# Move degree scaling and output normalisation to the scalar engine, split the edge weights into bf16 parts, and reschedule the incidence work

A Trainium2 kernel in raw Bass, reviewed for correctness before it was run.

## The reference

~~~python
import numpy as np
import jax
import jax.numpy as jnp
def _softmax(x, axis=-1):
    return jax.nn.softmax(x, axis=axis)
def _gelu(x):
    return jax.nn.gelu(x, approximate=True)
def _silu(x):
    return jax.nn.silu(x)
def _sigmoid(x):
    return jax.nn.sigmoid(x)
def _layernorm(x, axis=-1, eps=1e-05):
    m = jnp.mean(x, axis=axis, keepdims=True)
    v = jnp.var(x, axis=axis, keepdims=True)
    return (x - m) / jnp.sqrt(v + eps)
def _scatter_add(tgt, idx, src, axis=0):
    return tgt.at[idx].add(src)
def _segment_sum(src, seg, n):
    return jax.ops.segment_sum(src, seg, n)
kernel_name = 'mk_adj_resnorm_d1_adj_r2_60206b'
def setup_inputs(seed: int=0):
    np.random.seed(seed)
    _w = jnp.asarray
    def _rec_inputs():
        import jax
        import jax.numpy as jnp
        _gk = jax.random.key(seed)
        x = 7.22e-05 + 1 * jax.random.normal(jax.random.fold_in(_gk, 1), (128, 128, 256), jnp.float32)
        _a = jax.random.bernoulli(jax.random.fold_in(_gk, 2), 0.125, (128, 128, 128))
        _a = jnp.logical_or(_a, jnp.swapaxes(_a, -1, -2))
        _a = jnp.logical_or(_a, jnp.eye(128, dtype=bool))
        _af = _a.astype(jnp.float32)
        _af = _af * jax.random.uniform(jax.random.fold_in(_gk, 3), (128, 128, 128), jnp.float32, 0.05, 1)
        adj = _af
        return (x, adj)
    x, adj = _rec_inputs()
    def _L0_gnn_setup():
        import jax, jax.numpy as jnp
        import numpy as np
        EPS_LN = 1e-05
        def hypergraph_conv(x, adj, W, b):
            N, C, _ = adj.shape
            H = (adj != 0).astype(x.dtype)
            w = adj.reshape(N, -1)[:, :C]
            xw = jnp.einsum('ncd,hd->nch', x, W)
            Dn = jnp.einsum('nce,ne->nc', H, w)
            Dn = jnp.where(Dn > 0, 1.0 / Dn, 0.0)
            Be = H.sum(axis=1)
            Be = jnp.where(Be > 0, 1.0 / Be, 0.0)
            m = Be[:, :, None] * jnp.einsum('nce,nch->neh', H, xw)
            out = Dn[:, :, None] * jnp.einsum('nce,neh->nch', H, m)
            return out + b
        def layer_norm(x, g, b):
            mu = jnp.mean(x, axis=-1, keepdims=True)
            var = jnp.var(x, axis=-1, keepdims=True)
            return (x - mu) * jax.lax.rsqrt(var + EPS_LN) * g + b
        key = jax.random.key(seed)
        ks = jax.random.split(key, 4)
        N, C, Din, Dh, Dout = (16, 512, 256, 512, 256)
        x = jax.random.normal(ks[0], (N, C, Din), dtype=jnp.float32)
        adj = jax.random.uniform(ks[1], (N, C, C), dtype=jnp.float32, minval=0.1, maxval=1.0)
        W1 = jax.random.normal(ks[2], (Dh, Din), dtype=jnp.float32) * (1.0 / np.sqrt(Din))
        b1 = jnp.zeros((Dh,), dtype=jnp.float32)
        gamma = jnp.ones((Dh,), dtype=jnp.float32)
        beta = jnp.zeros((Dh,), dtype=jnp.float32)
        W2 = jax.random.normal(ks[3], (Dout, Dh), dtype=jnp.float32) * (1.0 / np.sqrt(Dh))
        b2 = jnp.zeros((Dout,), dtype=jnp.float32)
        return {'x': x, 'adj': adj, 'W1': W1, 'b1': b1, 'gamma': gamma, 'beta': beta, 'W2': W2, 'b2': b2}
    _L0_gnn_all = _L0_gnn_setup()
    _L0_gnn_in = {k: v for k, v in _L0_gnn_all.items() if k in ('W1', 'b1', 'gamma', 'beta', 'W2', 'b2')}
    del _L0_gnn_all
    return {'x': x, 'adj': adj, 'L0_gnn_W1': _L0_gnn_in['W1'], 'L0_gnn_b1': _L0_gnn_in['b1'], 'L0_gnn_gamma': _L0_gnn_in['gamma'], 'L0_gnn_beta': _L0_gnn_in['beta'], 'L0_gnn_W2': _L0_gnn_in['W2'], 'L0_gnn_b2': _L0_gnn_in['b2']}
def reference(x, adj, L0_gnn_W1, L0_gnn_b1, L0_gnn_gamma, L0_gnn_beta, L0_gnn_W2, L0_gnn_b2):
    import jax
    import jax.numpy as jnp
    def _L0_gnn_ref(x, adj, W1, b1, gamma, beta, W2, b2):
        import jax, jax.numpy as jnp
        import numpy as np
        EPS_LN = 1e-05
        def hypergraph_conv(x, adj, W, b):
            N, C, _ = adj.shape
            H = (adj != 0).astype(x.dtype)
            w = adj.reshape(N, -1)[:, :C]
            xw = jnp.einsum('ncd,hd->nch', x, W)
            Dn = jnp.einsum('nce,ne->nc', H, w)
            Dn = jnp.where(Dn > 0, 1.0 / Dn, 0.0)
            Be = H.sum(axis=1)
            Be = jnp.where(Be > 0, 1.0 / Be, 0.0)
            m = Be[:, :, None] * jnp.einsum('nce,nch->neh', H, xw)
            out = Dn[:, :, None] * jnp.einsum('nce,neh->nch', H, m)
            return out + b
        def layer_norm(x, g, b):
            mu = jnp.mean(x, axis=-1, keepdims=True)
            var = jnp.var(x, axis=-1, keepdims=True)
            return (x - mu) * jax.lax.rsqrt(var + EPS_LN) * g + b
        h = jax.nn.relu(hypergraph_conv(x, adj, W1, b1))
        h = layer_norm(h, gamma, beta)
        y = hypergraph_conv(h, adj, W2, b2)
        return y + x
    x = _layernorm(x + _L0_gnn_ref(x, adj, L0_gnn_W1, L0_gnn_b1, L0_gnn_gamma, L0_gnn_beta, L0_gnn_W2, L0_gnn_b2), axis=-1)
    return x
_drawn_inputs = setup_inputs
def setup_inputs(seed=0):
    import zlib
    import numpy as np
    out = dict(_drawn_inputs(seed))
    spreads = {'L0_gnn_b1': (0.0, 0.1),
     'L0_gnn_gamma': (1.0, 0.2),
     'L0_gnn_beta': (0.0, 0.1),
     'L0_gnn_b2': (0.0, 0.545)}
    factors = {}
    for name, (base, spread) in spreads.items():
        noise = np.random.default_rng([zlib.crc32(name.encode()), seed]).standard_normal(out[name].shape)
        drawn = base * np.exp(spread * noise) if base else spread * noise
        out[name] = jnp.asarray(drawn.astype(out[name].dtype))
    for name, factor in factors.items():
        out[name] = (out[name] * factor).astype(out[name].dtype)
    return out
~~~

## The kernel before

This version passed the check below.

~~~python
import concourse.bass as bass
from concourse import mybir
from contextlib import ExitStack
F32 = mybir.dt.float32
F32R = mybir.dt.float32r
BF16 = mybir.dt.bfloat16
ALU = mybir.AluOpType
ACT = mybir.ActivationFunctionType
AX = mybir.AxisListType
P = 128
LN_EPS = 1e-5
TINY = 1.1754944e-38
def hypergraph_block(nc, x, adj, w1, b1, gamma, beta, w2, b2, out):
    graphs, nodes, d_in = x.shape
    d_hid = w1.shape[0]
    assert nodes == P and d_in == w2.shape[0]
    DB = d_in // P
    HB = d_hid // P
    G4 = 512 // P
    GROUPS = graphs // G4
    PAIRS = GROUPS // 2
    ctx = ExitStack()
    with ctx:
        def sb(name, shape, dt=F32):
            return ctx.enter_context(nc.sbuf_tensor(name, shape, dt))
        def sem(name):
            return ctx.enter_context(nc.semaphore(name))
        ident = sb("ident", [P, P])
        ident_bf = sb("ident_bf", [P, P], BF16)
        ones_row = sb("ones_row", [1, P])
        ones_sq = sb("ones_sq", [P, P])
        ones_bf = sb("ones_bf", [P, 1], BF16)
        minus_half = sb("minus_half", [P, 2])
        eps = sb("eps", [P, 2])
        w1_rows = sb("w1_rows", [P, HB, d_in])
        w2_rows = sb("w2_rows", [P, DB, d_hid])
        w2_scaled = sb("w2_scaled", [P, DB, d_hid])
        w2_centred = sb("w2_centred", [P, DB, d_hid])
        w2_beta = sb("w2_beta", [P, DB, d_hid])
        gamma_row = sb("gamma_row", [1, d_hid])
        beta_row = sb("beta_row", [1, d_hid])
        b1_row = sb("b1_row", [1, d_hid])
        b2_row = sb("b2_row", [1, d_in])
        first_rows = sb("first_rows", [P, P])
        w2_sum = sb("w2_sum", [P, DB])
        w2_mean = sb("w2_mean", [P, DB])
        t_col = sb("t_col", [P, DB])
        t_wide = sb("t_wide", [P, DB, P])
        b1_col = sb("b1_col", [P, HB])
        b2_half = sb("b2_half", [P, 2, d_in])
        t_all = sb("t_all", [P, d_in])
        edge_w = sb("edge_w", [P, graphs])
        w1_hi = sb("w1_hi", [P, DB, d_hid], F32R)
        w1_lo = sb("w1_lo", [P, DB, d_hid], F32R)
        w2_hi = sb("w2_hi", [P, HB, d_in], F32R)
        w2_lo = sb("w2_lo", [P, HB, d_in], F32R)
        adj_sb = sb("adj_sb", [P, 2, G4, P])
        x_sb = sb("x_sb", [P, 2, G4, d_in])
        xb_sb = sb("xb_sb", [P, 2, G4, d_in])
        at_sb = sb("at_sb", [P, 2, G4, P])
        out_sb = sb("out_sb", [P, 2, G4, d_in])
        inc_bf = sb("inc_bf", [P, G4, P], BF16)
        inc_t = sb("inc_t", [P, G4, P])
        safe = sb("safe", [P, 2 * G4])
        inv = sb("inv", [P, 2 * G4])
        d_pos = sb("d_pos", [P, G4])
        d_inv = sb("d_inv", [P, G4])
        scaled = sb("scaled", [P, G4, P])
        scaled_t = sb("scaled_t", [P, G4, P])
        u_hi = sb("u_hi", [P, DB, G4 * P], F32R)
        u_lo = sb("u_lo", [P, DB, G4 * P], F32R)
        h_sb = sb("h_sb", [P, HB, G4 * P])
        h_hi = sb("h_hi", [P, HB, G4 * P], F32R)
        h_lo = sb("h_lo", [P, HB, G4 * P], F32R)
        v_sb = sb("v_sb", [P, G4, d_in])
        z_sb = sb("z_sb", [P, G4, d_in])
        h_stats = sb("h_stats", [P, G4, 6])
        h_mv = sb("h_mv", [P, G4, 2])
        h_var = sb("h_var", [P, G4])
        h_rstd = sb("h_rstd", [P, G4])
        z_stats = sb("z_stats", [P, G4, 6])
        z_mv = sb("z_mv", [P, G4, 2])
        z_var = sb("z_var", [P, G4])
        z_rstd = sb("z_rstd", [P, G4])
        bank = [ctx.enter_context(nc.psum_tensor(f"bank{i}", [P, 512], F32)) for i in range(8)]
        ps_hid = bank[0:2]
        ps_v = bank[2:4]
        ps_ht = bank[4:6]
        ps_adj = bank[6]
        ps_y = bank[7]
        rows_in = sem("rows_in")
        w_in = sem("w_in")
        adj_in = [sem(f"adj_in{p}") for p in range(2)]
        x_in = [sem(f"x_in{p}") for p in range(2)]
        stored = [sem(f"stored{p}") for p in range(2)]
        zeroed = sem("zeroed")
        consts = sem("consts")
        rows_spread = sem("rows_spread")
        w1_turned = sem("w1_turned")
        edge_turned = sem("edge_turned")
        w2_prep = sem("w2_prep")
        w2_turned = sem("w2_turned")
        t_spread = sem("t_spread")
        set_hi = sem("set_hi")
        set_up = sem("set_up")
        inc_turned = sem("inc_turned")
        sums_done = sem("sums_done")
        scaled_turned = sem("scaled_turned")
        at_done = sem("at_done")
        u_done = sem("u_done")
        hid_done = sem("hid_done")
        ht_done = sem("ht_done")
        v_done = sem("v_done")
        y_done = sem("y_done")
        inc_t_ready = sem("inc_t_ready")
        scaled_t_ready = sem("scaled_t_ready")
        at_ready = sem("at_ready")
        u_hi_ready = sem("u_hi_ready")
        h_hi_ready = sem("h_hi_ready")
        inc_ready = sem("inc_ready")
        sums_safe = sem("sums_safe")
        inv_ready = sem("inv_ready")
        d_inv_ready = sem("d_inv_ready")
        scaled_ready = sem("scaled_ready")
        u_lo_ready = sem("u_lo_ready")
        h_lo_ready = sem("h_lo_ready")
        h_stats_ready = sem("h_stats_ready")
        stats_seen = sem("stats_seen")
        h_mv_ready = sem("h_mv_ready")
        v_ready = sem("v_ready")
        z_ready = sem("z_ready")
        z_stats_ready = sem("z_stats_ready")
        z_mv_ready = sem("z_mv_ready")
        out_ready = sem("out_ready")
        xb_ready = sem("xb_ready")
        h_eps = sem("h_eps")
        h_rstd_ready = sem("h_rstd_ready")
        z_eps = sem("z_eps")
        z_rstd_ready = sem("z_rstd_ready")
        adj_dram = adj.rearrange("n i e -> i n e")
        x_dram = x.rearrange("n c d -> c n d")
        out_dram = out.rearrange("n c d -> c n d")
        def wait(eng, s, value):
            if not isinstance(value, int) or value > 0:
                eng.wait_ge(s, value)
        def grp(k, off):
            return 2 * k + off
        def graph0(k, off):
            return 2 * G4 * k + G4 * off
        def loads(k, off):
            return 16 * k + 16 * (off // 2 + 1)
        def over_groups(eng, iteration):
            iteration(0, 0, True, False)
            iteration(0, 1, False, False)
            with eng.Fori(1, PAIRS - 1) as k:
                for off in range(2):
                    iteration(k, off, False, False)
            iteration(PAIRS - 1, 0, False, False)
            iteration(PAIRS - 1, 1, False, True)
        block = ctx.enter_context(nc.Block())
        @block.sync
        def _(sp):
            def load_adj(k, off):
                sp.dma_start(adj_sb[:, off % 2], adj_dram[:, bass.ds(graph0(k, off), G4)]
                             ).then_inc(adj_in[off % 2], 16)
            def load_x(k, off):
                sp.dma_start(x_sb[:, off % 2], x_dram[:, bass.ds(graph0(k, off), G4)]
                             ).then_inc(x_in[off % 2], 16)
            def store(k, off):
                wait(sp, out_ready, G4 * (grp(k, off) + 1))
                sp.dma_start(out_dram[:, bass.ds(graph0(k, off), G4)], out_sb[:, off % 2]
                             ).then_inc(stored[off % 2], 16)
            load_adj(0, 0)
            sp.dma_start(gamma_row[:, :], gamma.rearrange("(a n) -> a n", a=1)).then_inc(rows_in, 16)
            sp.dma_start(beta_row[:, :], beta.rearrange("(a n) -> a n", a=1)).then_inc(rows_in, 16)
            sp.dma_start(b1_row[:, :], b1.rearrange("(a n) -> a n", a=1)).then_inc(rows_in, 16)
            sp.dma_start(b2_row[:, :], b2.rearrange("(a n) -> a n", a=1)).then_inc(rows_in, 16)
            sp.dma_start(first_rows[:, :], adj[:, 0, :]).then_inc(w_in, 16)
            sp.dma_start(w1_rows[:, :, :], w1.rearrange("(b p) d -> p b d", p=P)).then_inc(w_in, 16)
            sp.dma_start(w2_rows[:, :, :], w2.rearrange("(b p) h -> p b h", p=P)).then_inc(w_in, 16)
            load_x(0, 0)
            load_adj(0, 1)
            load_x(0, 1)
            def iteration(k, off, first, last):
                g = grp(k, off)
                if not (last or (off == 0 and isinstance(k, int) and k == PAIRS - 1)):
                    wait(sp, scaled_ready, g + 1)
                    load_adj(k, off + 2)
                    wait(sp, u_done, DB * (g + 1))
                    wait(sp, xb_ready, 2 * (g + 1))
                    load_x(k, off + 2)
                if not first:
                    store(k, off - 1)
            over_groups(sp, iteration)
            store(PAIRS - 1, 1)
            for p in range(2):
                sp.wait_ge(stored[p], 16 * PAIRS)
        @block.gpsimd
        def _(pool):
            nc.gpsimd.memset(ident[:, :], 0.0).then_inc(zeroed, 1)
            nc.gpsimd.memset(ident_bf[:, :], 0.0).then_inc(zeroed, 1)
            nc.gpsimd.memset(ones_row[:, :], 1.0)
            nc.gpsimd.memset(ones_sq[:, :], 1.0)
            nc.gpsimd.memset(ones_bf[:, :], 1.0)
            nc.gpsimd.memset(minus_half[:, :], -0.5)
            nc.gpsimd.memset(eps[:, :], LN_EPS)
            pool.wait_ge(zeroed, 2)
            for m in (ident, ident_bf):
                nc.gpsimd.affine_select(out=m[:, :], in_=m[:, :], compare_op=ALU.not_equal, fill=1.0,
                                        base=0, pattern=[[-1, P]], channel_multiplier=1).then_inc(consts, 1)
            def residual(k, off):
                g, p = grp(k, off), off % 2
                wait(pool, x_in[p], loads(k, off))
                wait(pool, z_ready, 2 * (g - 1))
                for q in range(2):
                    nc.gpsimd.tensor_tensor(xb_sb[:, p, 2 * q:2 * q + 2], x_sb[:, p, 2 * q:2 * q + 2],
                                            b2_half[:, :, :], ALU.add).then_inc(xb_ready, 1)
            def rstd(k, off, q, mv, mv_ready, var, eps_done, r, r_ready):
                n = 2 * grp(k, off) + q
                cols = slice(2 * q, 2 * q + 2)
                wait(pool, mv_ready, 2 * n + 2)
                nc.gpsimd.tensor_tensor(var[:, cols], mv[:, cols, 1], eps[:, :], ALU.add
                                        ).then_inc(eps_done, 1)
                wait(pool, eps_done, n + 1)
                nc.gpsimd.tensor_tensor(r[:, cols], var[:, cols], minus_half[:, :], ALU.pow
                                        ).then_inc(r_ready, 1)
            def h_scale(k, off, q):
                wait(pool, v_ready, G4 * (grp(k, off) - 1) + 2 * q + 2)
                rstd(k, off, q, h_mv, h_mv_ready, h_var, h_eps, h_rstd, h_rstd_ready)
            def z_scale(k, off, q):
                wait(pool, out_ready, G4 * (grp(k, off) - 1) + 2 * q + 2)
                rstd(k, off, q, z_mv, z_mv_ready, z_var, z_eps, z_rstd, z_rstd_ready)
            pool.wait_ge(set_up, 2)
            residual(0, 0)
            def iteration(k, off, first, last):
                if not first:
                    h_scale(k, off - 1, 1)
                    z_scale(k, off - 1, 0)
                    z_scale(k, off - 1, 1)
                if not last:
                    residual(k, off + 1)
                h_scale(k, off, 0)
            over_groups(pool, iteration)
            h_scale(PAIRS - 1, 1, 1)
            z_scale(PAIRS - 1, 1, 0)
            z_scale(PAIRS - 1, 1, 1)
        @block.scalar
        def _(act):
            def h_block(k, off, hb):
                g = grp(k, off)
                wait(act, hid_done, HB * g + hb + 1)
                if hb == 0:
                    wait(act, v_done, G4 * g)
                    wait(act, ht_done, G4 * g)
                    wait(act, h_lo_ready, HB * g)
                nc.scalar.activation(h_sb[:, hb], ps_hid[hb % 2][:, :], ACT.Relu, bias=b1_col[:, hb:hb + 1])
                nc.scalar.activation(h_hi[:, hb], ps_hid[hb % 2][:, :], ACT.Relu, bias=b1_col[:, hb:hb + 1]
                                     ).then_inc(h_hi_ready, 1)
            def copy_inc_t(k, off):
                g = grp(k, off)
                wait(act, inc_turned, g + 1)
                wait(act, at_done, g)
                nc.scalar.activation(inc_t[:, :, :], ps_adj[:, 0:256].bitcast(BF16), ACT.Copy
                                     ).then_inc(inc_t_ready, 1)
            def scale_t(k, off):
                g = grp(k, off)
                wait(act, scaled_turned, g + 1)
                wait(act, at_done, g)
                for j in range(G4):
                    nc.scalar.activation(scaled_t[:, j], ps_adj[:, j * P:(j + 1) * P], ACT.Copy,
                                         scale=inv[:, j:j + 1]).then_inc(scaled_t_ready, 1)
            def copy_at(k, off):
                g = grp(k, off)
                wait(act, at_done, g + 1)
                wait(act, y_done, 2 * (g - 1))
                nc.scalar.activation(at_sb[:, off % 2], ps_adj[:, :], ACT.Copy).then_inc(at_ready, 1)
            def u_high(k, off):
                g = grp(k, off)
                wait(act, hid_done, HB * g)
                for db in range(DB):
                    wait(act, u_done, DB * g + db + 1)
                    nc.scalar.activation(u_hi[:, db], ps_hid[db][:, :], ACT.Copy).then_inc(u_hi_ready, 1)
            act.wait_ge(edge_turned, 1)
            nc.scalar.activation(edge_w[:, :], bank[5][:, 0:graphs], ACT.Copy).then_inc(set_hi, 1)
            act.wait_ge(w1_turned, 1)
            for db in range(DB):
                nc.scalar.activation(w1_hi[:, db], bank[3 + db][:, :], ACT.Copy).then_inc(set_hi, 1)
            act.wait_ge(w2_turned, 1)
            for i in range(2):
                nc.scalar.activation(w2_hi[:, 2 * i:2 * i + 2], bank[i][:, :], ACT.Copy).then_inc(set_hi, 1)
            act.wait_ge(set_up, 3)
            copy_inc_t(0, 0)
            scale_t(0, 0)
            copy_at(0, 0)
            u_high(0, 0)
            def iteration(k, off, first, last):
                for hb in range(HB):
                    if hb == 3 and not last:
                        copy_inc_t(k, off + 1)
                    h_block(k, off, hb)
                if not last:
                    scale_t(k, off + 1)
                    copy_at(k, off + 1)
                    u_high(k, off + 1)
            over_groups(act, iteration)
        @block.vector
        def _(dve):
            def incidence(k, off):
                g, p = grp(k, off), off % 2
                wait(dve, adj_in[p], loads(k, off))
                wait(dve, inc_turned, g)
                wait(dve, sums_done, g)
                nc.vector.tensor_scalar(inc_bf[:, :, :], adj_sb[:, p], 0.0, None, ALU.not_equal
                                        ).then_inc(inc_ready, 1)
            def inverses(k, off):
                g, p = grp(k, off), off % 2
                wait(dve, sums_done, g + 1)
                wait(dve, scaled_t_ready, G4 * g)
                wait(dve, scaled_ready, g)
                nc.vector.tensor_scalar(safe[:, 0:G4], ps_adj[:, 0:G4], 1.0, None, ALU.max).then_inc(sums_safe, 1)
                nc.vector.tensor_scalar(safe[:, G4:2 * G4], ps_adj[:, G4:2 * G4], TINY, None, ALU.max
                                        ).then_inc(sums_safe, 1)
                nc.vector.tensor_scalar(d_pos[:, :], ps_adj[:, G4:2 * G4], 0.0, None, ALU.is_gt
                                        ).then_inc(sums_safe, 1)
                wait(dve, sums_safe, 3 * g + 3)
                nc.vector.reciprocal(inv[:, :], safe[:, :]).then_inc(inv_ready, 1)
                wait(dve, inv_ready, g + 1)
                nc.vector.tensor_tensor(d_inv[:, :], inv[:, G4:2 * G4], d_pos[:, :], ALU.mult
                                        ).then_inc(d_inv_ready, 1)
                wait(dve, d_inv_ready, g + 1)
                for j in range(G4):
                    last = nc.vector.tensor_scalar(scaled[:, j], adj_sb[:, p, j], 0.0, d_inv[:, j:j + 1],
                                                   ALU.not_equal, ALU.mult)
                last.then_inc(scaled_ready, 1)
            def u_low(k, off):
                g = grp(k, off)
                for db in range(DB):
                    wait(dve, u_hi_ready, DB * g + db + 1)
                    nc.vector.tensor_tensor(u_lo[:, db], ps_hid[db][:, :], u_hi[:, db].bitcast(F32),
                                            ALU.subtract).then_inc(u_lo_ready, 1)
            def h_low(k, off, hb):
                g = grp(k, off)
                wait(dve, h_hi_ready, HB * g + hb + 1)
                nc.vector.tensor_tensor(h_lo[:, hb], h_sb[:, hb], h_hi[:, hb].bitcast(F32),
                                        ALU.subtract).then_inc(h_lo_ready, 1)
            def h_variance(k, off, b):
                n = G4 * grp(k, off) + b
                wait(dve, ht_done, n + 1)
                wait(dve, h_rstd_ready, 2 * (grp(k, off) - 1) + b // 2 + 1)
                nc.vector.bn_stats(h_stats[:, b], ps_ht[b % 2][:, :]).then_inc(h_stats_ready, 1)
                wait(dve, h_stats_ready, n + 1)
                dve.sem_inc(stats_seen, 1)
                nc.vector.bn_aggr(h_mv[:, b], h_stats[:, b]).then_inc(h_mv_ready, 1)
            def v_rows(k, off, q):
                g = grp(k, off)
                wait(dve, h_rstd_ready, 2 * g + q + 1)
                wait(dve, v_done, G4 * g + 2 * q + 2)
                for b in (2 * q, 2 * q + 1):
                    nc.vector.scalar_tensor_tensor(v_sb[:, b], ps_v[q][:, (b % 2) * d_in:(b % 2 + 1) * d_in],
                                                   h_rstd[:, b:b + 1], t_all[:, :], ALU.mult, ALU.add
                                                   ).then_inc(v_ready, 1)
            def z_rows(k, off, q):
                g, p, n = grp(k, off), off % 2, 2 * grp(k, off) + q
                wait(dve, y_done, n + 1)
                wait(dve, xb_ready, n + 1)
                wait(dve, out_ready, G4 * (g - 1) + 2 * q + 2)
                nc.vector.scalar_tensor_tensor(z_sb[:, 2 * q:2 * q + 2].rearrange("p a d -> p (a d)"),
                                               xb_sb[:, p, 2 * q:2 * q + 2].rearrange("p a d -> p (a d)"),
                                               2.0, ps_y[:, :], ALU.mult, ALU.add).then_inc(z_ready, 1)
                wait(dve, z_ready, n + 1)
                for b in (2 * q, 2 * q + 1):
                    nc.vector.bn_stats(z_stats[:, b], z_sb[:, b]).then_inc(z_stats_ready, 1)
                for b in (2 * q, 2 * q + 1):
                    wait(dve, z_stats_ready, G4 * g + b + 1)
                    dve.sem_inc(stats_seen, 1)
                    nc.vector.bn_aggr(z_mv[:, b], z_stats[:, b]).then_inc(z_mv_ready, 1)
            def normalise(k, off, q):
                g, p = grp(k, off), off % 2
                wait(dve, z_rstd_ready, 2 * g + q + 1)
                wait(dve, stored[p], loads(k, off - 2))
                for b in (2 * q, 2 * q + 1):
                    nc.vector.tensor_scalar(out_sb[:, p, b], z_sb[:, b], z_mv[:, b, 0:1], z_rstd[:, b:b + 1],
                                            ALU.subtract, ALU.mult).then_inc(out_ready, 1)
            incidence(0, 0)
            dve.wait_ge(rows_spread, 1)
            for a in range(2):
                nc.vector.tensor_scalar(b2_half[:, a], bank[2][:, 0:d_in], 0.5, None, ALU.mult
                                        ).then_inc(set_up, 1)
            nc.vector.tensor_copy(b1_col[:, :], bank[2][:, d_in:d_in + HB]).then_inc(set_up, 1)
            dve.wait_ge(w_in, 48)
            for db in range(DB):
                nc.vector.tensor_tensor(w2_scaled[:, db], w2_rows[:, db], bank[0][:, :], ALU.mult
                                        ).then_inc(w2_prep, 1)
                nc.vector.tensor_tensor(w2_beta[:, db], w2_rows[:, db], bank[1][:, :], ALU.mult
                                        ).then_inc(w2_prep, 1)
            dve.wait_ge(w2_prep, 2 * DB)
            nc.vector.tensor_reduce(w2_sum[:, :], w2_scaled[:, :, :], AX.X, ALU.add).then_inc(w2_prep, 1)
            nc.vector.tensor_reduce(t_col[:, :], w2_beta[:, :, :], AX.X, ALU.add).then_inc(w2_prep, 1)
            dve.wait_ge(w2_prep, 2 * DB + 2)
            nc.vector.tensor_scalar(w2_mean[:, :], w2_sum[:, :], 1.0 / d_hid, None, ALU.mult).then_inc(w2_prep, 1)
            dve.wait_ge(consts, 2)
            for db in range(DB):
                nc.vector.tensor_scalar(t_wide[:, db], ones_sq[:, :], t_col[:, db:db + 1], None, ALU.mult
                                        ).then_inc(w2_prep, 1)
            dve.wait_ge(w2_prep, 3 * DB + 3)
            for db in range(DB):
                nc.vector.tensor_scalar(w2_centred[:, db], w2_scaled[:, db], w2_mean[:, db:db + 1], None,
                                        ALU.subtract).then_inc(w2_prep, 1)
            dve.wait_ge(set_hi, 1 + DB)
            for db in range(DB):
                nc.vector.tensor_tensor(w1_lo[:, db], bank[3 + db][:, :], w1_hi[:, db].bitcast(F32),
                                        ALU.subtract).then_inc(set_up, 1)
            dve.wait_ge(set_hi, 3 + DB)
            for i in range(2):
                nc.vector.tensor_tensor(w2_lo[:, 2 * i:2 * i + 2], bank[i][:, :],
                                        w2_hi[:, 2 * i:2 * i + 2].bitcast(F32), ALU.subtract).then_inc(set_up, 1)
            dve.wait_ge(t_spread, 1)
            nc.vector.tensor_copy(t_all[:, :], bank[7][:, 0:d_in]).then_inc(set_up, 1)
            dve.wait_ge(set_up, 6 + DB)
            inverses(0, 0)
            incidence(0, 1)
            u_low(0, 0)
            def iteration(k, off, first, last):
                if not first:
                    v_rows(k, off - 1, 1)
                wait(dve, v_done, G4 * grp(k, off))
                h_low(k, off, 0)
                if not first:
                    z_rows(k, off - 1, 0)
                h_low(k, off, 1)
                h_low(k, off, 2)
                if not last:
                    inverses(k, off + 1)
                h_low(k, off, 3)
                if not first:
                    z_rows(k, off - 1, 1)
                    normalise(k, off - 1, 0)
                if not (last or (off == 0 and isinstance(k, int) and k == PAIRS - 1)):
                    incidence(k, off + 2)
                h_variance(k, off, 0)
                if not first:
                    normalise(k, off - 1, 1)
                h_variance(k, off, 1)
                h_variance(k, off, 2)
                v_rows(k, off, 0)
                if not last:
                    u_low(k, off + 1)
                h_variance(k, off, 3)
            over_groups(dve, iteration)
            v_rows(PAIRS - 1, 1, 1)
            for q in range(2):
                z_rows(PAIRS - 1, 1, q)
            for q in range(2):
                normalise(PAIRS - 1, 1, q)
        @block.tensor
        def _(pe):
            def turn_incidence(k, off):
                g = grp(k, off)
                wait(pe, inc_ready, g + 1)
                wait(pe, at_ready, g)
                for j in range(G4):
                    last = nc.tensor.transpose(ps_adj[:, j * 64:(j + 1) * 64].bitcast(BF16), inc_bf[:, j],
                                               ident_bf[:, :])
                last.then_inc(inc_turned, 1)
            def sums(k, off):
                wait(pe, inc_t_ready, grp(k, off) + 1)
                for j in range(G4):
                    nc.tensor.matmul(ps_adj[:, j:j + 1], inc_bf[:, j], ones_bf[:, :], start=True, stop=True)
                for j in range(G4):
                    last = nc.tensor.matmul(ps_adj[:, G4 + j:G4 + j + 1], inc_t[:, j],
                                            edge_w[:, bass.ds(graph0(k, off) + j, 1)], start=True, stop=True)
                last.then_inc(sums_done, 1)
            def turn_scaled(k, off):
                wait(pe, scaled_ready, grp(k, off) + 1)
                for j in range(G4):
                    last = nc.tensor.transpose(ps_adj[:, j * P:(j + 1) * P], scaled[:, j], ident[:, :])
                last.then_inc(scaled_turned, 1)
            def make_at(k, off):
                wait(pe, scaled_t_ready, G4 * (grp(k, off) + 1))
                for j in range(G4):
                    last = nc.tensor.matmul(ps_adj[:, j * P:(j + 1) * P], inc_t[:, j], scaled_t[:, j],
                                            start=True, stop=True)
                last.then_inc(at_done, 1)
            def make_u(k, off):
                g, p = grp(k, off), off % 2
                wait(pe, at_ready, g + 1)
                wait(pe, x_in[p], loads(k, off))
                wait(pe, h_hi_ready, HB * g)
                for db in range(DB):
                    for j in range(G4):
                        last = nc.tensor.matmul(ps_hid[db][:, j * P:(j + 1) * P],
                                                x_sb[:, p, j, db * P:(db + 1) * P], at_sb[:, p, j],
                                                start=True, stop=True)
                    last.then_inc(u_done, 1)
            def hidden(k, off, hb):
                g = grp(k, off)
                cols = slice(hb * P, (hb + 1) * P)
                acc = ps_hid[hb % 2]
                if hb == 0:
                    wait(pe, u_lo_ready, DB * g + 1)
                    wait(pe, u_hi_ready, DB * g + DB)
                elif hb >= 2:
                    wait(pe, h_hi_ready, HB * g + hb - 1)
                terms = [(w, u_hi, db) for db in range(DB) for w in (w1_hi, w1_lo)]
                terms += [(w1_hi, u_lo, db) for db in range(DB)]
                for i, (w, u, db) in enumerate(terms):
                    if hb == 0 and i == len(terms) - 1:
                        wait(pe, u_lo_ready, DB * g + DB)
                    last = nc.tensor.matmul(acc[:, :], w[:, db, cols], u[:, db], start=(i == 0),
                                            stop=(i == len(terms) - 1))
                last.then_inc(hid_done, 1)
            def turn_h(k, off, b):
                n = G4 * grp(k, off) + b
                if b == 0:
                    wait(pe, h_hi_ready, HB * grp(k, off) + HB)
                wait(pe, h_stats_ready, n - 1)
                for hb in range(HB):
                    last = nc.tensor.transpose(ps_ht[b % 2][:, hb * P:(hb + 1) * P],
                                               h_sb[:, hb, b * P:(b + 1) * P], ident[:, :])
                last.then_inc(ht_done, 1)
            def second(k, off, b):
                g = grp(k, off)
                nodes_b = slice(b * P, (b + 1) * P)
                acc = ps_v[b // 2][:, (b % 2) * d_in:(b % 2 + 1) * d_in]
                if b % 2 == 0:
                    wait(pe, v_ready, G4 * (g - 1) + b + 2)
                for hb in range(HB):
                    if b == 0:
                        wait(pe, h_lo_ready, HB * g + hb + 1)
                    terms = [(h_hi, w2_hi), (h_hi, w2_lo), (h_lo, w2_hi)]
                    for i, (h, w) in enumerate(terms):
                        last = nc.tensor.matmul(acc, h[:, hb, nodes_b], w[:, hb], start=(hb == 0 and i == 0),
                                                stop=(hb == HB - 1 and i == 2))
                last.then_inc(v_done, 1)
            def mix(k, off, q):
                g, p = grp(k, off), off % 2
                wait(pe, v_ready, G4 * g + 2 * q + 2)
                wait(pe, z_ready, 2 * g + q)
                for b in (2 * q, 2 * q + 1):
                    last = nc.tensor.matmul(ps_y[:, (b % 2) * d_in:(b % 2 + 1) * d_in], at_sb[:, p, b], v_sb[:, b],
                                            start=True, stop=True)
                last.then_inc(y_done, 1)
            pe.wait_ge(rows_in, 64)
            pe.wait_ge(consts, 2)
            nc.tensor.matmul(bank[0][:, :], ones_row[:, :], gamma_row[:, :], start=True, stop=True)
            nc.tensor.matmul(bank[1][:, :], ones_row[:, :], beta_row[:, :], start=True, stop=True)
            for hb in range(HB):
                nc.tensor.matmul(bank[2][:, d_in + hb:d_in + hb + 1], b1_row[:, hb * P:(hb + 1) * P],
                                 ones_row[:, 0:1], start=True, stop=True)
            nc.tensor.matmul(bank[2][:, 0:d_in], ones_row[:, :], b2_row[:, :], start=True, stop=True
                             ).then_inc(rows_spread, 1)
            pe.wait_ge(w_in, 48)
            nc.tensor.transpose(bank[5][:, 0:graphs], first_rows[:, :], ident[:, :]).then_inc(edge_turned, 1)
            for db in range(DB):
                for hb in range(HB):
                    last = nc.tensor.transpose(bank[3 + db][:, hb * P:(hb + 1) * P],
                                               w1_rows[:, hb, db * P:(db + 1) * P], ident[:, :])
            last.then_inc(w1_turned, 1)
            pe.wait_ge(w2_prep, 4 * DB + 3)
            for hb in range(HB):
                for db in range(DB):
                    last = nc.tensor.transpose(bank[hb // 2][:, (hb % 2) * d_in + db * P:(hb % 2) * d_in + (db + 1) * P],
                                               w2_centred[:, db, hb * P:(hb + 1) * P], ident[:, :])
            last.then_inc(w2_turned, 1)
            for db in range(DB):
                last = nc.tensor.matmul(bank[7][:, db * P:(db + 1) * P], t_wide[:, db], ident[:, :],
                                        start=True, stop=True)
            last.then_inc(t_spread, 1)
            turn_incidence(0, 0)
            pe.wait_ge(set_hi, 1)
            sums(0, 0)
            turn_scaled(0, 0)
            make_at(0, 0)
            pe.wait_ge(set_up, 6 + DB)
            make_u(0, 0)
            def iteration(k, off, first, last):
                hidden(k, off, 0)
                hidden(k, off, 1)
                if not first:
                    mix(k, off - 1, 0)
                hidden(k, off, 2)
                if not last:
                    turn_incidence(k, off + 1)
                hidden(k, off, 3)
                if not last:
                    sums(k, off + 1)
                if not first:
                    mix(k, off - 1, 1)
                turn_h(k, off, 0)
                second(k, off, 0)
                if not last:
                    turn_scaled(k, off + 1)
                turn_h(k, off, 1)
                second(k, off, 1)
                if not last:
                    make_at(k, off + 1)
                turn_h(k, off, 2)
                second(k, off, 2)
                if not last:
                    make_u(k, off + 1)
                turn_h(k, off, 3)
                second(k, off, 3)
            over_groups(pe, iteration)
            mix(PAIRS - 1, 1, 0)
            mix(PAIRS - 1, 1, 1)
_INS = ["x", "adj", "L0_gnn_W1", "L0_gnn_b1", "L0_gnn_gamma", "L0_gnn_beta", "L0_gnn_W2", "L0_gnn_b2"]
def kernel(**inputs):
    import numpy as np
    import concourse.bacc as bacc
    from concourse.bass_utils import run_bass_kernel_spmd as run
    nc = bacc.Bacc("TRN2", target_bir_lowering=False, num_devices=1)
    arrays, args = {}, []
    for name in _INS:
        a = np.ascontiguousarray(inputs[name])
        arrays[f"in_{name}"] = a
        args.append(nc.dram_tensor(f"in_{name}", a.shape, mybir.dt.from_np(a.dtype), kind="ExternalInput").ap())
    out = nc.dram_tensor("out", arrays["in_x"].shape, F32, kind="ExternalOutput").ap()
    hypergraph_block(nc, *args, out)
    r = run(nc, [arrays], core_ids=[0])
    return r.results[0]["out"]
~~~

## The change

The change takes load off the vector engine and shortens the matmuls that form the node degrees. The edge weights are split once into three bf16 parts, so the degree sums run as bf16 matmuls three columns wide, and a small reduce joins the parts without losing fp32 accuracy. The incidence scaling and the final layer-norm write move to the scalar engine, with gpsimd supplying the shift `-mean * rstd`. The incidence transpose and the sums also start earlier in each iteration, and the adjacency buffer is released as soon as the incidence is built.

~~~diff
--- before.py
+++ after.py
@@ -31,8 +31,9 @@
         ones_sq = sb("ones_sq", [P, P])
         ones_bf = sb("ones_bf", [P, 1], BF16)
         minus_half = sb("minus_half", [P, 2])
         eps = sb("eps", [P, 2])
+        zeros = sb("zeros", [P, 2])
         w1_rows = sb("w1_rows", [P, HB, d_in])
         w2_rows = sb("w2_rows", [P, DB, d_hid])
         w2_scaled = sb("w2_scaled", [P, DB, d_hid])
         w2_centred = sb("w2_centred", [P, DB, d_hid])
@@ -49,8 +50,10 @@
         b1_col = sb("b1_col", [P, HB])
         b2_half = sb("b2_half", [P, 2, d_in])
         t_all = sb("t_all", [P, d_in])
         edge_w = sb("edge_w", [P, graphs])
+        edge_rest = sb("edge_rest", [P, 2, graphs])
+        edge_parts = sb("edge_parts", [P, 3 * graphs], BF16)
         w1_hi = sb("w1_hi", [P, DB, d_hid], F32R)
         w1_lo = sb("w1_lo", [P, DB, d_hid], F32R)
         w2_hi = sb("w2_hi", [P, HB, d_in], F32R)
         w2_lo = sb("w2_lo", [P, HB, d_in], F32R)
@@ -60,8 +63,10 @@
         at_sb = sb("at_sb", [P, 2, G4, P])
         out_sb = sb("out_sb", [P, 2, G4, d_in])
         inc_bf = sb("inc_bf", [P, G4, P], BF16)
         inc_t = sb("inc_t", [P, G4, P])
+        inc_t_bf = sb("inc_t_bf", [P, G4, P], BF16)
+        d_sum = sb("d_sum", [P, G4])
         safe = sb("safe", [P, 2 * G4])
         inv = sb("inv", [P, 2 * G4])
         d_pos = sb("d_pos", [P, G4])
         d_inv = sb("d_inv", [P, G4])
@@ -81,8 +86,10 @@
         z_stats = sb("z_stats", [P, G4, 6])
         z_mv = sb("z_mv", [P, G4, 2])
         z_var = sb("z_var", [P, G4])
         z_rstd = sb("z_rstd", [P, G4])
+        z_scaled_mean = sb("z_scaled_mean", [P, G4])
+        z_shift = sb("z_shift", [P, G4])
         bank = [ctx.enter_context(nc.psum_tensor(f"bank{i}", [P, 512], F32)) for i in range(8)]
         ps_hid = bank[0:2]
         ps_v = bank[2:4]
         ps_ht = bank[4:6]
@@ -98,8 +105,9 @@
         rows_spread = sem("rows_spread")
         w1_turned = sem("w1_turned")
         edge_turned = sem("edge_turned")
         w2_prep = sem("w2_prep")
+        edge_split = sem("edge_split")
         w2_turned = sem("w2_turned")
         t_spread = sem("t_spread")
         set_hi = sem("set_hi")
         set_up = sem("set_up")
@@ -117,8 +125,9 @@
         at_ready = sem("at_ready")
         u_hi_ready = sem("u_hi_ready")
         h_hi_ready = sem("h_hi_ready")
         inc_ready = sem("inc_ready")
+        d_summed = sem("d_summed")
         sums_safe = sem("sums_safe")
         inv_ready = sem("inv_ready")
         d_inv_ready = sem("d_inv_ready")
         scaled_ready = sem("scaled_ready")
@@ -136,8 +145,10 @@
         h_eps = sem("h_eps")
         h_rstd_ready = sem("h_rstd_ready")
         z_eps = sem("z_eps")
         z_rstd_ready = sem("z_rstd_ready")
+        z_mean_scaled = sem("z_mean_scaled")
+        z_shift_ready = sem("z_shift_ready")
         adj_dram = adj.rearrange("n i e -> i n e")
         x_dram = x.rearrange("n c d -> c n d")
         out_dram = out.rearrange("n c d -> c n d")
         def wait(eng, s, value):
@@ -183,9 +194,9 @@
             load_x(0, 1)
             def iteration(k, off, first, last):
                 g = grp(k, off)
                 if not (last or (off == 0 and isinstance(k, int) and k == PAIRS - 1)):
-                    wait(sp, scaled_ready, g + 1)
+                    wait(sp, inc_ready, g + 1)
                     load_adj(k, off + 2)
                     wait(sp, u_done, DB * (g + 1))
                     wait(sp, xb_ready, 2 * (g + 1))
                     load_x(k, off + 2)
@@ -203,8 +214,9 @@
             nc.gpsimd.memset(ones_sq[:, :], 1.0)
             nc.gpsimd.memset(ones_bf[:, :], 1.0)
             nc.gpsimd.memset(minus_half[:, :], -0.5)
             nc.gpsimd.memset(eps[:, :], LN_EPS)
+            nc.gpsimd.memset(zeros[:, :], 0.0)
             pool.wait_ge(zeroed, 2)
             for m in (ident, ident_bf):
                 nc.gpsimd.affine_select(out=m[:, :], in_=m[:, :], compare_op=ALU.not_equal, fill=1.0,
                                         base=0, pattern=[[-1, P]], channel_multiplier=1).then_inc(consts, 1)
@@ -229,8 +241,15 @@
                 rstd(k, off, q, h_mv, h_mv_ready, h_var, h_eps, h_rstd, h_rstd_ready)
             def z_scale(k, off, q):
                 wait(pool, out_ready, G4 * (grp(k, off) - 1) + 2 * q + 2)
                 rstd(k, off, q, z_mv, z_mv_ready, z_var, z_eps, z_rstd, z_rstd_ready)
+                n, cols = 2 * grp(k, off) + q, slice(2 * q, 2 * q + 2)
+                wait(pool, z_rstd_ready, n + 1)
+                nc.gpsimd.tensor_tensor(z_scaled_mean[:, cols], z_mv[:, cols, 0], z_rstd[:, cols], ALU.mult
+                                        ).then_inc(z_mean_scaled, 1)
+                wait(pool, z_mean_scaled, n + 1)
+                nc.gpsimd.tensor_tensor(z_shift[:, cols], zeros[:, :], z_scaled_mean[:, cols], ALU.subtract
+                                        ).then_inc(z_shift_ready, 1)
             pool.wait_ge(set_up, 2)
             residual(0, 0)
             def iteration(k, off, first, last):
                 if not first:
@@ -259,10 +278,18 @@
             def copy_inc_t(k, off):
                 g = grp(k, off)
                 wait(act, inc_turned, g + 1)
                 wait(act, at_done, g)
+                nc.scalar.activation(inc_t_bf[:, :, :], ps_adj[:, 0:256].bitcast(BF16), ACT.Copy)
                 nc.scalar.activation(inc_t[:, :, :], ps_adj[:, 0:256].bitcast(BF16), ACT.Copy
                                      ).then_inc(inc_t_ready, 1)
+            def scale(k, off):
+                g = grp(k, off)
+                wait(act, d_inv_ready, g + 1)
+                wait(act, scaled_turned, g)
+                for j in range(G4):
+                    nc.scalar.activation(scaled[:, j], inc_bf[:, j], ACT.Copy, scale=d_inv[:, j:j + 1]
+                                         ).then_inc(scaled_ready, 1)
             def scale_t(k, off):
                 g = grp(k, off)
                 wait(act, scaled_turned, g + 1)
                 wait(act, at_done, g)
@@ -279,8 +306,15 @@
                 wait(act, hid_done, HB * g)
                 for db in range(DB):
                     wait(act, u_done, DB * g + db + 1)
                     nc.scalar.activation(u_hi[:, db], ps_hid[db][:, :], ACT.Copy).then_inc(u_hi_ready, 1)
+            def normalise(k, off, q):
+                g, p = grp(k, off), off % 2
+                wait(act, z_shift_ready, 2 * g + q + 1)
+                wait(act, stored[p], loads(k, off - 2))
+                for b in (2 * q, 2 * q + 1):
+                    nc.scalar.activation(out_sb[:, p, b], z_sb[:, b], ACT.Identity, scale=z_rstd[:, b:b + 1],
+                                         bias=z_shift[:, b:b + 1]).then_inc(out_ready, 1)
             act.wait_ge(edge_turned, 1)
             nc.scalar.activation(edge_w[:, :], bank[5][:, 0:graphs], ACT.Copy).then_inc(set_hi, 1)
             act.wait_ge(w1_turned, 1)
             for db in range(DB):
@@ -289,50 +323,57 @@
             for i in range(2):
                 nc.scalar.activation(w2_hi[:, 2 * i:2 * i + 2], bank[i][:, :], ACT.Copy).then_inc(set_hi, 1)
             act.wait_ge(set_up, 3)
             copy_inc_t(0, 0)
+            scale(0, 0)
             scale_t(0, 0)
             copy_at(0, 0)
             u_high(0, 0)
             def iteration(k, off, first, last):
                 for hb in range(HB):
-                    if hb == 3 and not last:
+                    if hb == 2 and not last:
                         copy_inc_t(k, off + 1)
                     h_block(k, off, hb)
-                if not last:
+                if not first:
+                    normalise(k, off - 1, 0)
+                if not last:
+                    scale(k, off + 1)
                     scale_t(k, off + 1)
                     copy_at(k, off + 1)
+                if not first:
+                    normalise(k, off - 1, 1)
+                if not last:
                     u_high(k, off + 1)
             over_groups(act, iteration)
+            for q in range(2):
+                normalise(PAIRS - 1, 1, q)
         @block.vector
         def _(dve):
             def incidence(k, off):
                 g, p = grp(k, off), off % 2
                 wait(dve, adj_in[p], loads(k, off))
                 wait(dve, inc_turned, g)
-                wait(dve, sums_done, g)
+                wait(dve, scaled_ready, G4 * g)
                 nc.vector.tensor_scalar(inc_bf[:, :, :], adj_sb[:, p], 0.0, None, ALU.not_equal
                                         ).then_inc(inc_ready, 1)
             def inverses(k, off):
-                g, p = grp(k, off), off % 2
+                g = grp(k, off)
                 wait(dve, sums_done, g + 1)
                 wait(dve, scaled_t_ready, G4 * g)
-                wait(dve, scaled_ready, g)
+                wait(dve, scaled_ready, G4 * g)
                 nc.vector.tensor_scalar(safe[:, 0:G4], ps_adj[:, 0:G4], 1.0, None, ALU.max).then_inc(sums_safe, 1)
-                nc.vector.tensor_scalar(safe[:, G4:2 * G4], ps_adj[:, G4:2 * G4], TINY, None, ALU.max
+                nc.vector.tensor_reduce(d_sum[:, :], ps_adj[:, G4:G4 + 3 * G4].rearrange("p (j w) -> p j w", w=3),
+                                        AX.X, ALU.add).then_inc(d_summed, 1)
+                wait(dve, d_summed, g + 1)
+                nc.vector.tensor_scalar(safe[:, G4:2 * G4], d_sum[:, :], TINY, None, ALU.max
                                         ).then_inc(sums_safe, 1)
-                nc.vector.tensor_scalar(d_pos[:, :], ps_adj[:, G4:2 * G4], 0.0, None, ALU.is_gt
+                nc.vector.tensor_scalar(d_pos[:, :], d_sum[:, :], 0.0, None, ALU.is_gt
                                         ).then_inc(sums_safe, 1)
                 wait(dve, sums_safe, 3 * g + 3)
                 nc.vector.reciprocal(inv[:, :], safe[:, :]).then_inc(inv_ready, 1)
                 wait(dve, inv_ready, g + 1)
                 nc.vector.tensor_tensor(d_inv[:, :], inv[:, G4:2 * G4], d_pos[:, :], ALU.mult
                                         ).then_inc(d_inv_ready, 1)
-                wait(dve, d_inv_ready, g + 1)
-                for j in range(G4):
-                    last = nc.vector.tensor_scalar(scaled[:, j], adj_sb[:, p, j], 0.0, d_inv[:, j:j + 1],
-                                                   ALU.not_equal, ALU.mult)
-                last.then_inc(scaled_ready, 1)
             def u_low(k, off):
                 g = grp(k, off)
                 for db in range(DB):
                     wait(dve, u_hi_ready, DB * g + db + 1)
@@ -373,15 +414,8 @@
                 for b in (2 * q, 2 * q + 1):
                     wait(dve, z_stats_ready, G4 * g + b + 1)
                     dve.sem_inc(stats_seen, 1)
                     nc.vector.bn_aggr(z_mv[:, b], z_stats[:, b]).then_inc(z_mv_ready, 1)
-            def normalise(k, off, q):
-                g, p = grp(k, off), off % 2
-                wait(dve, z_rstd_ready, 2 * g + q + 1)
-                wait(dve, stored[p], loads(k, off - 2))
-                for b in (2 * q, 2 * q + 1):
-                    nc.vector.tensor_scalar(out_sb[:, p, b], z_sb[:, b], z_mv[:, b, 0:1], z_rstd[:, b:b + 1],
-                                            ALU.subtract, ALU.mult).then_inc(out_ready, 1)
             incidence(0, 0)
             dve.wait_ge(rows_spread, 1)
             for a in range(2):
                 nc.vector.tensor_scalar(b2_half[:, a], bank[2][:, 0:d_in], 0.5, None, ALU.mult
@@ -405,8 +439,18 @@
             dve.wait_ge(w2_prep, 3 * DB + 3)
             for db in range(DB):
                 nc.vector.tensor_scalar(w2_centred[:, db], w2_scaled[:, db], w2_mean[:, db:db + 1], None,
                                         ALU.subtract).then_inc(w2_prep, 1)
+            dve.wait_ge(set_hi, 1)
+            parts = edge_parts[:, :].rearrange("p (n w) -> p w n", w=3)
+            rest = edge_w[:, :]
+            for i in range(3):
+                nc.vector.tensor_copy(parts[:, i], rest).then_inc(edge_split, 1)
+                if i < 2:
+                    dve.wait_ge(edge_split, 2 * i + 1)
+                    nc.vector.tensor_tensor(edge_rest[:, i], rest, parts[:, i], ALU.subtract).then_inc(edge_split, 1)
+                    dve.wait_ge(edge_split, 2 * i + 2)
+                    rest = edge_rest[:, i]
             dve.wait_ge(set_hi, 1 + DB)
             for db in range(DB):
                 nc.vector.tensor_tensor(w1_lo[:, db], bank[3 + db][:, :], w1_hi[:, db].bitcast(F32),
                                         ALU.subtract).then_inc(set_up, 1)
@@ -433,14 +477,11 @@
                     inverses(k, off + 1)
                 h_low(k, off, 3)
                 if not first:
                     z_rows(k, off - 1, 1)
-                    normalise(k, off - 1, 0)
                 if not (last or (off == 0 and isinstance(k, int) and k == PAIRS - 1)):
                     incidence(k, off + 2)
                 h_variance(k, off, 0)
-                if not first:
-                    normalise(k, off - 1, 1)
                 h_variance(k, off, 1)
                 h_variance(k, off, 2)
                 v_rows(k, off, 0)
                 if not last:
@@ -449,10 +490,8 @@
             over_groups(dve, iteration)
             v_rows(PAIRS - 1, 1, 1)
             for q in range(2):
                 z_rows(PAIRS - 1, 1, q)
-            for q in range(2):
-                normalise(PAIRS - 1, 1, q)
         @block.tensor
         def _(pe):
             def turn_incidence(k, off):
                 g = grp(k, off)
@@ -466,13 +505,14 @@
                 wait(pe, inc_t_ready, grp(k, off) + 1)
                 for j in range(G4):
                     nc.tensor.matmul(ps_adj[:, j:j + 1], inc_bf[:, j], ones_bf[:, :], start=True, stop=True)
                 for j in range(G4):
-                    last = nc.tensor.matmul(ps_adj[:, G4 + j:G4 + j + 1], inc_t[:, j],
-                                            edge_w[:, bass.ds(graph0(k, off) + j, 1)], start=True, stop=True)
+                    last = nc.tensor.matmul(ps_adj[:, G4 + 3 * j:G4 + 3 * j + 3], inc_t_bf[:, j],
+                                            edge_parts[:, bass.ds(3 * graph0(k, off) + 3 * j, 3)],
+                                            start=True, stop=True)
                 last.then_inc(sums_done, 1)
             def turn_scaled(k, off):
-                wait(pe, scaled_ready, grp(k, off) + 1)
+                wait(pe, scaled_ready, G4 * (grp(k, off) + 1))
                 for j in range(G4):
                     last = nc.tensor.transpose(ps_adj[:, j * P:(j + 1) * P], scaled[:, j], ident[:, :])
                 last.then_inc(scaled_turned, 1)
             def make_at(k, off):
@@ -566,25 +606,25 @@
                 last = nc.tensor.matmul(bank[7][:, db * P:(db + 1) * P], t_wide[:, db], ident[:, :],
                                         start=True, stop=True)
             last.then_inc(t_spread, 1)
             turn_incidence(0, 0)
-            pe.wait_ge(set_hi, 1)
+            pe.wait_ge(edge_split, 5)
             sums(0, 0)
             turn_scaled(0, 0)
             make_at(0, 0)
             pe.wait_ge(set_up, 6 + DB)
             make_u(0, 0)
             def iteration(k, off, first, last):
                 hidden(k, off, 0)
                 hidden(k, off, 1)
+                if not last:
+                    turn_incidence(k, off + 1)
                 if not first:
                     mix(k, off - 1, 0)
                 hidden(k, off, 2)
                 if not last:
-                    turn_incidence(k, off + 1)
+                    sums(k, off + 1)
                 hidden(k, off, 3)
-                if not last:
-                    sums(k, off + 1)
                 if not first:
                     mix(k, off - 1, 1)
                 turn_h(k, off, 0)
                 second(k, off, 0)
~~~

## The check

The check is the build for the chip, then a run in the instruction-level simulator with its race detector on. The run must end, and the outputs must be finite and agree with the reference within bounds. The ways it can end:

A. it passes
B. a data race: two accesses to the same memory (SBUF, PSUM or DRAM) that nothing orders, a PSUM bank conflict among them
C. a semaphore race: a wait that different increments can meet, or an increment or clear that is not ordered with a wait and can change what the wait sees
D. deadlock or hang: instructions wait on each other for ever, whether the build finds the cycle, the simulator stops, or the run times out
E. NaN or inf turns up in an output or on the way
F. wrong values: finite, but they differ from the reference by more than the check allows
G. a read of memory that was never written or still holds another tile's data, or an access out of bounds
H. the build refuses the kernel: no space, an operand or instruction that the hardware rules do not allow, or a check of the builder such as low-precision accumulation
I. the chip stops the program with an error

## The review, before the run

Here `graphs` = 128, `G4` = 4, 32 groups, `PAIRS` = 16, `DB` = 2, `HB` = 4. Below, g is the group of the current iteration.

**ps_adj (bank 6).** The order within a group is transpose, `copy_inc_t`, sums, `inverses`, `turn_scaled`, `scale_t`, `make_at`, `copy_at`.
- The earlier `turn_incidence` still has `wait(pe, at_ready, g)`, so the previous `copy_at` has finished.
- `sums` waits for `inc_t_ready`, raised by the second of two in-order activations. The unsignalled first write, to `inc_t_bf`, follows the pattern `h_block` already uses for `h_sb`.
- `turn_scaled` now waits for `G4 * (grp(k, off) + 1)`. That follows `d_inv_ready` through the scalar engine, so all vector reads of the bank are over. No two engines meet in it.

**inc_bf.** Its readers are `turn_incidence`, `sums` and now `scale`. `incidence` waits for `inc_turned` and `scaled_ready, G4 * g`. The dropped `sums_done` wait is covered, because `inverses` of the preceding group already waited for it on the vector engine.

**adj_sb.** `incidence` is now the only reader, so `wait(sp, inc_ready, g + 1)` suffices. Each `adj_in` semaphore still has one load in flight.

**d_inv, d_pos, inv, d_sum.** `inverses` waits for `scaled_ready` and `scaled_t_ready` at 4g. Together these cover scalar reads of `d_inv` and `inv`. They also cover the old `d_pos` read, through `d_inv_ready`. `sums_safe` still gains three per group, and `d_summed` gains one.

**Edge split.** `edge_split` goes 1, 2, 3, 4, 5, with waits at 1, 2, 3 and 4 on the vector engine and 5 on the tensor engine. The split waits for `set_hi` 1, which needs only `edge_turned`, so setup has no cycle.

**Indices.** Column 3n+w matches `3 * graph0(k, off) + 3 * j`; the last slice ends at 384. PSUM columns 4 to 15 are all written before the reduce. Odd graphs start at an odd multiple of two bytes, legal for bf16 under the element-size alignment rule on the Trainium skill's SBUF page.

**Normalisation buffers.** `z_scale` waits for `out_ready` of the previous group before rewriting `z_rstd`, `z_scaled_mean` and `z_shift`. `z_rows` waits for the same count before rewriting `z_sb`, and transitively `z_mv` and `z_stats`. `out_sb` keeps its `stored[p]` wait: for group 2k-1 the count is 16k-16, exactly the k-1 earlier odd stores. The `zeros` memset precedes the affine selects, as `eps` does, so the `consts` to `set_up` chain covers both.

**Deadlock, the least trusted place.** The scalar engine now sits in several chains:
- In iteration g, `normalise(g-1, 0)` precedes `scale(g+1)`. It needs `z_scale(g-1, 0)`, which needs `z_rows(g-1, 0)`. The vector engine issues that before `inverses(g+1)`, and its `y_done` comes from a mix before `hidden(2)`.
- `inverses(g+1)` needs `sums(g+1)`, which needs `copy_inc_t` after `h_block` 1. That needs only hidden 0, hidden 1 and the moved transpose.
- `incidence(g+2)` waits for `scale(g+1)`, whose inputs are all earlier on the vector queue.
- `normalise(g-1, 1)` comes before `u_high(g+1)` and needs `z_rows(g-1, 1)`, issued before `u_low(g+1)`.
- The store for g-3, which frees the output slot, is in SP iteration g-2.
- The epilogue's `normalise(31, q)` needs gpsimd's last `z_scale` and 240 on `stored[1]`, which is 15 stores.

No cycle appears in the first, steady or last iterations.

**Numerics.** Three bf16 parts hold about 24 bits, 0/1 products are exact, and accumulation is fp32. An empty degree still gives exactly 0, with `d_pos` clearing the large reciprocal. `z*rstd - mean*rstd` has no harmful cancellation, since the mean is small beside the spread.

**Build.** New SBUF use is about 3 KiB per partition on roughly 130 KiB. There are four more semaphores. Gpsimd touches no PSUM. `Identity` with pointer scale and bias is an ordinary activation.

Chances: A 91%, B 2%, C 1%, D 2%, E 0.5%, F 1%, G 0.5%, H 1.5%, I 0.5%.

Forecast: A.

## The result

The version passed the check.

## Which parts matter

Each of these was run through the same check:

- the change without its part at lines 298 to 334 (from `if hb == 3 and not last:`) of the kernel before: failed with a data race ("RaceCondition: Single-core race (core 0) / READ(adj_sb) without proper synchronization with prior op WRITE(adj_sb) that updates adj_in0 to 32, but this READ only waited on adj_in0 >= 16. The prior op is SDMA packets on HWDGE queue of SP (qSPDynamicHW) engines 0,1,2,3,4,5,6,7,8,9,10,11,12,13,14,15 (#11 on engine 0). / Prior Instruction I-64 :  SP DMACopy wait:S[inc_ready]>=1 out=[dt.float32@adj_sb_set:[[1024, 128], [128, 4], [1, 128]]] in=[dt.float32@in_adj_set+131072:[[128, 128], [16384, 4], [1, 128]]] queue=qSPDynamicHW mode=Copy oob_is_err=True cce_op=")
- the change without its part at lines 377 to 442 (from `def normalise(k, off, q):`) of the kernel before: deadlocked ("DeadlockException: Deadlock detected! / simulate(): machine quiescent with 35 timeline(s) still parked — deadlock: /   core 0 I-1491: parked on SemWait { wait: SyncWait { sync_type: semaphore, id: 114, ant_name: Some("edge_split"), wait_mode: sem_ge_imm, wait_value: Some(5), wait_reg: None }, receive_overhead_ns: 12 }")

## Why

**Early release of `adj_sb`.** SP now reloads a slot after `wait(sp, inc_ready, g + 1)`. This is legal because `incidence` is the only remaining reader: `scale` builds `scaled` from `inc_bf[:, j]`, not from `adj_sb`.

The run without lines 298 to 334 decides this place. It puts back the vector loop that reads `adj_sb[:, p, j]` and keeps the early release. The detector names the load behind `S[inc_ready]>=1`, which raises `adj_in0` to 32, against a read that waited only for 16. The offset 131072 is graph 8, so the write is group 2's load into slot 0. The message does not name the reader. By the code it is the old `scaled` loop of group 0, since `incidence(0, 0)` has finished when `inc_ready` reaches 1.

**`inc_bf`, the new holder.** `scale` reads it late, so `incidence` waits `wait(dve, scaled_ready, G4 * g)`. Keeping only the old `sums_done` wait would let the next incidence overwrite the buffer while the scalar engine still reads it (not run).

**Units of `scaled_ready`.** It now rises four times per group. Each remaining wait is scaled to match: `G4 * g` in `incidence` and `inverses`, and `G4 * (grp(k, off) + 1)` in `turn_scaled`. A leftover `grp(k, off) + 1` in `turn_scaled` would let group 0's transposes start after the first of four writes, and in later groups would already be met by earlier groups' increments (not run).

**Edge parts.** The vector engine raises `edge_split` five times during set-up, before `w1_lo`. The tensor engine waits for 5 after `turn_incidence(0, 0)` and before `sums(0, 0)`. The run without lines 377 to 442 removes those increments and keeps the wait. It ends with the core parked on `edge_split` at 5. That is a wait with no producer, not a cycle.

**Normalisation on the scalar engine.** The path `z_rows`, gpsimd `z_scale`, scalar `normalise` now ends on a third engine.
- `z_sb` is protected by `wait(dve, out_ready, G4 * (g - 1) + 2 * q + 2)`.
- `z_rstd` and `z_shift` are protected by the same count in `z_scale`.
- `out_sb` is protected by `wait(act, stored[p], loads(k, off - 2))`. For group 31 this is `loads(15, -1)` = 240, which is fifteen stores of slot 1.

**Order of the queues.** In iteration g the tensor engine runs `sums(g+1)` between `hidden(2)` and `hidden(3)`. The scalar engine runs `copy_inc_t(g+1)` before `h_block` 2, so of iteration g's tensor work that copy needs only hidden 0, hidden 1 and the moved transpose. Placing the copy after `h_block` 3 would close a cycle. `h_block` 3 would wait for `hidden(3)`, which stands behind `sums` on the tensor queue, and `sums` would wait for the copy (not run).

`normalise(g-1, 0)` stands before `scale(g+1)` on the scalar queue. What it needs, `z_rows(g-1, 0)`, stands before `inverses(g+1)` on the vector queue. Its `mix` stands before `hidden(2)` on the tensor queue. These dependencies point backwards.

**Numbers.** The three-wide matmuls each use `start=True` on their own columns. By the Trainium skill's PSUM page, starting a group clears status bits over the bank, not data, so columns written earlier survive. Three bf16 parts hold about 24 bits, and the `d_pos` factor still zeroes an empty degree.

**Not settled.** Both left-out runs mix old and new code, so they show that the parts depend on each other and do not test each line. Whether fewer than three parts would meet the bounds was not run. The moves on the tensor queue were not tested alone.

## On a chip

The tensor engine reads `edge_parts[:, bass.ds(3 * graph0(k, off) + 3 * j, 3)]` at starts that, for odd graphs, are only 2-byte aligned and are held in a register inside the loop. The Trainium skill's SBUF page makes element alignment the rule, but its list of measured SBUF reads at such addresses names VectorE, GpSimd and DMA, not TensorE, so a chip run is what would confirm it.

## The review in hindsight

The forecast was right. One deciding step was "`incidence` is now the only reader, so `wait(sp, inc_ready, g + 1)` suffices": putting the vector reader back produced exactly the race on `adj_sb` that this step excludes. The other was the count "`edge_split` goes 1, 2, 3, 4, 5" against the wait at 5; without those increments the run parked on that wait.

The place it trusted least, the chains through the scalar engine, was closed by setting out each queue's order for iteration g. The passing run agrees. No left-out run probes those chains by themselves. No real flaw stands out in the steps.

## What to carry to other kernels

When a buffer is released earlier, list all its remaining readers on every engine: the early reload here was safe only because the last late reader had moved to another buffer, and restoring that reader gave a race at once. When a wait is pointed at a new semaphore, find the increments that reach its value; with them left out, this kernel deadlocked during set-up.
